# A change to a kernel

A Trainium2 kernel in raw Bass. Each change is traced through the code before it is run; then its result is given, and at the end why.

## The inputs

From the reference program:

~~~python
kernel_name = 'mk_gnn_resnorm_d4_gnn_r8_561e7b'
~~~

The reference program's inputs, by name, type and shape:

~~~text
x: float32 [12500, 16]
src: int32 [412500]
dst: int32 [412500]
edge_attr_16: float32 [412500, 16]
edge_type_8: int32 [412500]
L0_gnn_edge_emb: float32 [8, 256]
L0_gnn_w_ih: float32 [48, 16]
L0_gnn_w_hh: float32 [48, 16]
L0_gnn_b_ih: float32 [48]
L0_gnn_b_hh: float32 [48]
L1_gnn_We: float32 [16, 256]
L1_gnn_be: float32 [256]
L1_gnn_bias: float32 [16]
L2_gnn_W1: float32 [8, 16, 16]
L2_gnn_root1: float32 [16, 16]
L2_gnn_b1: float32 [16]
L2_gnn_W2: float32 [8, 16, 16]
L2_gnn_root2: float32 [16, 16]
L2_gnn_b2: float32 [16]
L3_gnn_W1: float32 [64, 32]
L3_gnn_b1: float32 [64]
L3_gnn_W2: float32 [16, 64]
L3_gnn_b2: float32 [16]
~~~

## The kernel

This version passes the check below. Parts that the changes do not touch are left out, as marked.

~~~python
from contextlib import ExitStack, contextmanager
import concourse.bass as bass
import concourse.mybir as mybir
import numpy as np
F32, I32, BF16 = mybir.dt.float32, mybir.dt.int32, mybir.dt.bfloat16
ALU = mybir.AluOpType
ACT = mybir.ActivationFunctionType
AX = mybir.AxisListType
P = 128
N_NODES = 12500
N_EDGES = 412500
D = 16
TYPES = 8
BLOCKS = -(-N_NODES // P)
# ... lines 15 to 23 left out
G = 4
# ... lines 25 to 30 left out
HID = 64
EPS = 1e-5
BOUNDED = "a block's range ends with the last tile, and a step or two of pads follow"
def memory(nc, ctx):
    m = type("Memory", (), {})()
    m.dma_sem = lambda name: ctx.enter_context(nc.semaphore(name))
    sb = lambda name, shape, dt=F32: ctx.enter_context(nc.sbuf_tensor(name, shape, dt))
    m.src_i = sb("src_i", [P, TILES], I32)
    m.dst_f = sb("dst_f", [P, TILES])
    m.type_b = sb("type_b", [P, TILES], BF16)
    m.src_lo = sb("src_lo", [P, TILES], BF16)
    m.src_hi = sb("src_hi", [P, TILES], BF16)
    m.dst_hi = sb("dst_hi", [P, TILES], BF16)
    m.x = sb("x", [P, BLOCKS, XW])
    m.r = sb("r", [P, BLOCKS, 4 * D])
    m.cnt = sb("cnt", [P, BLOCKS, TYPES])
    m.icnt = sb("icnt", [P, BLOCKS, TYPES])
# ... lines 48 to 59 stand in the diff
    m.zeros = sb("zeros", [P, 384])
    m.steps = sb("steps", [1, BLOCKS + 2], I32)
    m.last = sb("last", [1, BLOCKS], I32)
    m.tile0 = sb("tile0", [1, BLOCKS], I32)
    m.w0a = sb("w0a", [P, 4 * D])
    m.w0x = sb("w0x", [XW, 4 * D])
    m.w1a = sb("w1a", [P, D])
    m.w1b = sb("w1b", [P, D])
# ... lines 68 to 71 left out
    m.w3n = sb("w3n", [XW, 2 * HID])
    m.w3e = sb("w3e", [D, 2 * HID])
    m.w3v = sb("w3v", [2 * HID, 2 * D])
# ... lines 75 to 77 left out
def stage_semaphores(nc, prefix):
    with ExitStack() as ctx:
        used = []
        def sem(name):
            used.append(ctx.enter_context(nc.semaphore(f"{prefix}_{name}")))
            return used[-1]
        yield sem
        with nc.Block() as block:
            @block.sync
            def _(sp):
                for s in used:
                    sp.sem_clear(s)
def load_and_constants(nc, m, a, tables):
    with ExitStack() as ctx:
        sb = lambda name, shape, dt=F32: ctx.enter_context(nc.sbuf_tensor(name, shape, dt))
        pb = lambda name, shape: ctx.enter_context(nc.psum_tensor(name, shape, F32))
        sem = ctx.enter_context(stage_semaphores(nc, "load"))
# ... lines 95 to 105 left out
        ends = sb("ends", [P, 2, BLOCKS])
# ... lines 107 to 117 left out
        rows_ready, cols_in_psum, cols_taken, w0_in_psum, ends_ready, ends_in_psum, span_ready, span_in_psum = (
            sem(n) for n in ("rows_ready", "cols_in_psum", "cols_taken", "w0_in_psum", "ends_ready", "ends_in_psum",
# ... lines 120 to 122 left out
        with nc.Block() as block:
            @block.sync
            def _(sp):
# ... lines 126 to 175 left out
            def _(act):
# ... lines 177 to 179 left out
                def group(j):
# ... lines 181 to 183 left out
                    nc.scalar.copy(m.type_b[:, bass.ds(j * P, P)], ps_t[2][:, :]).then_inc(cols_taken, 1)
# ... lines 185 to 188 left out
            def _(pool):
                g = nc.gpsimd
                small = dict(allow_small_or_imprecise_dtypes=True)
                g.memset(m.ident[:, :], 0.0).then_inc(masks_zeroed, 1)
                g.memset(m.upper[:, :], 1.0).then_inc(masks_zeroed, 1)
                g.memset(m.lower[:, :], 1.0).then_inc(masks_zeroed, 1)
                pool.wait_ge(masks_zeroed, 3)
                g.affine_select(out=m.ident[:, :], in_=m.ident[:, :], compare_op=ALU.not_equal, fill=1.0, base=0,
                                pattern=[[-1, P]], channel_multiplier=1).then_inc(consts_made, 1)
                g.affine_select(out=m.upper[:, :], in_=m.upper[:, :], compare_op=ALU.is_gt, fill=0.0, base=0,
                                pattern=[[1, P]], channel_multiplier=-1).then_inc(consts_made, 1)
                g.affine_select(out=m.lower[:, :], in_=m.lower[:, :], compare_op=ALU.is_gt, fill=0.0, base=0,
                                pattern=[[-1, P]], channel_multiplier=1).then_inc(consts_made, 1)
                g.iota(m.iota[:, :], [[1, P]], base=0, channel_multiplier=0, **small)
# ... lines 203 to 208 stand in the diff
                g.iota(tnum[:, :], [[P, LOAD_GROUPS]], base=1, channel_multiplier=1, **small)
                g.iota(tback[:, :], [[-P, LOAD_GROUPS]], base=int(T_BIG), channel_multiplier=-1, **small)\
                    .then_inc(consts_made, 1)
            @block.tensor
            def _(pe):
                pe.wait_ge(consts_made, 4)
                with pe.Fori(0, LOAD_GROUPS) as j:
                    pe.wait_ge(rows_ready, j + 1)
                    pe.wait_ge(cols_taken, j)
                    for n in range(3):
                        last = nc.tensor.transpose(ps_t[n][:, :], row[n][:, :], m.ident[:, :])
# ... lines 220 to 222 left out
                pe.wait_ge(ends_ready, 1)
                nc.tensor.transpose(ps_e[0:BLOCKS, 0, :], ends[:, 0, :], m.ident[:, :])
                nc.tensor.transpose(ps_e[0:BLOCKS, 1, :], ends[:, 1, :], m.ident[:, :]).then_inc(ends_in_psum, 1)
# ... lines 226 to 231 left out
            def _(dve):
                v = nc.vector
                count = [0]
                def link(ins):
                    count[0] += 1
                    ins.then_inc(dve_step, 1)
                    dve.wait_ge(dve_step, count[0])
# ... lines 239 to 246 left out
                v.memset(m.zeros[:, :], 0.0)
                v.memset(m.x3[:, :, :], 0.0)
                v.memset(m.w0a[:, :], 0.0)
                dve.wait_ge(ids_in, 16 * 9)
                with dve.Fori(0, LOAD_GROUPS) as j:
                    dve.wait_ge(cols_in_psum, j)
                    for n in range(3):
                        last = v.tensor_copy(row[n][:, :], raw[n][:, bass.ds(j, 1), :])
                    last.then_inc(rows_ready, 1)
# ... lines 256 to 261 stand in the diff
                link(v.tensor_scalar(tmin[:, :], tmin[:, :], float(P), None, ALU.subtract))
                v.tensor_tensor(has[:, :, :], per_tile(tmin), per_block(m.first), ALU.is_lt)
                link(v.tensor_tensor(has2[:, :, :], per_tile(tmax), per_block(m.first), ALU.is_ge))
                link(v.tensor_tensor(has[:, :, :], has[:, :, :], has2[:, :, :], ALU.mult))
                link(v.tensor_tensor(has2[:, :, :], has[:, :, :], per_tile(tnum), ALU.mult))
                link(v.tensor_reduce(ends[:, 0, :], has2[:, :, :], AX.X, ALU.max))
                link(v.tensor_tensor(has2[:, :, :], has[:, :, :], per_tile(tback), ALU.mult))
                v.tensor_reduce(ends[:, 1, :], has2[:, :, :], AX.X, ALU.max).then_inc(ends_ready, 1)
# ... lines 270 to 272 left out
                link(v.tensor_reduce(span[:, 0:2], ps_e[0:BLOCKS, :, :], AX.X, ALU.max))
                link(v.tensor_scalar(span[:, 2:3], span[:, 1:2], -1.0, T_BIG, ALU.mult, ALU.add))
                link(v.tensor_scalar(span[:, 2:3], span[:, 2:3], float(REAL_TILES - 1), None, ALU.min))
                link(v.tensor_scalar(span[:, 0:1], span[:, 0:1], float(REAL_TILES), None, ALU.min))
                link(v.tensor_tensor(span[:, 3:4], span[:, 0:1], span[:, 2:3], ALU.subtract))
# ... lines 278 to 296 left out
def edge_pass(nc, m, name, table, by_attr=None, count=False, by_count=None, out_degree=False, weights=(), width=D):
# ... lines 298 to 300 left out
    with ExitStack() as ctx:
        sb = lambda n, shape, dt=F32: ctx.enter_context(nc.sbuf_tensor(f"{name}_{n}", shape, dt))
        pb = lambda n, shape: ctx.enter_context(nc.psum_tensor(f"{name}_{n}", shape, F32))
        sem = ctx.enter_context(stage_semaphores(nc, name))
# ... lines 305 to 307 left out
        sel = sb("sel", [P, G, P])
        outer = sb("outer", [P, G, cols + TYPES])
        node_row = sb("node_row", [P, P])
# ... lines 311 to 316 left out
        acc = pb("acc", [P, cols + (TYPES if count else 0)])
# ... lines 318 to 326 left out
        idx_ready, used, summed = sem("idx_ready"), sem("used"), sem("summed")
        landed = [m.dma_sem(f"{name}_landed{k}") for k in range(G)]
        attr_in = [m.dma_sem(f"{name}_attr_in{k}") for k in range(G)] if by_attr is not None else []
        row_made, block_summed, own_made, own_turned, turned_out, multiplied = (
            sem(n) for n in ("row_made", "block_summed", "own_made", "own_turned", "turned_out", "multiplied"))
        masked, ones_made, passed, sp_passed = sem("masked"), sem("ones_made"), sem("passed"), sem("sp_passed")
        def block_range(eng, b):
            i0 = eng.value_load(m.steps[0:1, bass.ds(b, 1)], min_val=0, max_val=1 << 20)
# ... lines 335 to 338 left out
        def tile(t0, i, i0, k=0, n=1, tiles=TILES):
# ... lines 340 to 343 left out
        with nc.Block() as block:
            @block.scalar
            def _(act):
# ... lines 347 to 354 left out
                def one_block(b):
                    i0, i1 = block_range(act, b)
                    t0 = first_tile(act, b)
                    with act.Fori(i0, i1) as i:
                        for k in range(G):
                            act.wait_ge(used, i * G + k + 1)
                            nc.scalar.copy(idx[:, slot(i, k)], m.src_i[:, tile(t0, i, i0, k)]).then_inc(idx_ready, 1)
# ... lines 362 to 372 left out
            def _(pool):
                n_steps = pool.value_load(m.steps[0:1, BLOCKS:BLOCKS + 1], min_val=1, max_val=1 << 20)
                with pool.Fori(0, n_steps, turn) as i:
                    for s in range(turn):
                        for k in range(G):
                            at = s * G + k
                            pool.wait_ge(landed[k], (i + s) * 16)
                            pool.sem_inc(passed, 1)
                            pool.wait_ge(idx_ready, i * G + at + 1)
                            pool.sem_inc(passed, 1)
# ... lines 383 to 386 left out
            if by_attr is not None:
                @block.sync
                def _(sp):
                    rows = by_attr.rearrange("(t p) f -> p t f", p=P)
                    with sp.Fori(0, BLOCKS) as b:
                        i0, i1 = block_range(sp, b)
                        t0 = first_tile(sp, b)
                        with sp.Fori(i0, i1) as i:
                            for k in range(G):
                                sp.wait_ge(attr_in[k], i * 16)
                                sp.sem_inc(sp_passed, 1)
                                sp.wait_ge(used, i * G + k + 1)
                                sp.sem_inc(sp_passed, 1)
# ... lines 400 to 402 left out
            def _(pe):
# ... lines 404 to 409 left out
                def one_block(b, before):
                    i0, i1 = block_range(pe, b)
                    zero = m.zeros[:, 0:acc.shape[1]]
                    nc.tensor.matmul(acc[:, :], m.zeros[:, 0:P], zero, start=True, stop=False, skip_group_check=True)
                    with pe.Fori(i0, i1) as i:
                        for k in range(G):
                            pe.wait_ge(used, i * G + k + 1 + RING)
                            if out_degree:
                                nc.tensor.matmul(hist[:, :], lo1[:, k, :], hi1[:, k, :], start=False, stop=False,
                                                 skip_group_check=True)
                            nc.tensor.matmul(acc[:, :], sel[:, k, :], outer[:, k, 0:acc.shape[1]], start=False,
                                             stop=False, skip_group_check=True).then_inc(summed, 1)
                    nc.tensor.matmul(acc[:, :], m.zeros[:, 0:P], zero, start=False, stop=True,
                                     skip_group_check=True).then_inc(block_summed, 1)
# ... lines 424 to 436 left out
                if out_degree:
                    nc.tensor.matmul(hist[:, :], zb[:, :], zb[:, 0:BLOCKS], start=False, stop=True,
                                     skip_group_check=True).then_inc(multiplied, 1)
            @block.vector
            def _(dve):
# ... lines 442 to 447 left out
                dve.sem_inc(used, RING)
                dve.sem_inc(summed, G)
                with dve.Fori(0, BLOCKS) as b:
                    i0, i1 = block_range(dve, b)
                    t0 = first_tile(dve, b)
                    v.tensor_scalar(node_row[:, :], m.iota[:, :], m.first[:, bass.ds(b, 1)], None,
                                    ALU.add).then_inc(row_made, 1)
                    with dve.Fori(i0, i1) as i:
                        dve.wait_ge(row_made, b + 1)
                        if out_degree:
                            dve.wait_ge(summed, i * G + 1)
                            v.tensor_scalar(mask[:, bass.ds((i & 1) * G, G)], m.dst_hi[:, tile(t0, i, i0, 0, G)], m.iota_blk[:, bass.ds(b, 1)],
                                            None, ALU.is_equal).then_inc(masked, 1)
                        for k in range(G):
                            dve.wait_ge(summed, i * G + k + 1)
# ... lines 463 to 475 left out
                            if attr is not None:
                                dve.wait_ge(attr_in[k], (i + 1) * 16)
                                v.tensor_tensor(out, attr[:, slot(i, k), :].squeeze(1).unsqueeze(2).to_broadcast([P, wide, D]),
                                                feats, ALU.mult).then_inc(used, 1)
                            else:
                                kinds = m.type_of_col[:, :].rearrange("p (w f) -> p w f", f=D)
                                v.scalar_tensor_tensor(out, kinds, m.type_b[:, tile(t0, i, i0, k)], feats,
                                                       ALU.is_equal, ALU.mult).then_inc(used, 1)
# ... lines 484 to 486 left out
                    dve.wait_ge(block_summed, b + 1)
                    if count:
                        v.tensor_copy(m.cnt[:, at, :].squeeze(1), acc[:, cols:cols + TYPES])
                    if by_count is not None:
                        v.tensor_tensor(own[:, 0:cols].rearrange("p (w f) -> p w f", f=D),
                                        acc[:, 0:cols].rearrange("p (w f) -> p w f", f=D),
                                        by_count[:, at, :].squeeze(1).unsqueeze(2).to_broadcast([P, TYPES, D]),
                                        ALU.mult).then_inc(own_made, 1)
                    else:
                        v.tensor_copy(own[:, 0:cols], acc[:, 0:cols]).then_inc(own_made, 1)
# ... lines 497 to 499 left out
def node_pass(nc, m, name, body, table_out=None):
    with ExitStack() as ctx:
        sb = lambda n, shape, dt=F32: ctx.enter_context(nc.sbuf_tensor(f"{name}_{n}", shape, dt))
        sem = ctx.enter_context(stage_semaphores(nc, name))
        tmp = [sb(f"tmp{n}", [P, BLOCKS, D]) for n in range(4)]
        one = [sb(f"one{n}", [P, BLOCKS]) for n in range(2)]
        step, to_act, from_act, x_ready = (sem(n) for n in ("step", "to_act", "from_act", "x_ready"))
        x_out = m.dma_sem(f"{name}_x_out")
        asked = []
        with nc.Block() as block:
            @block.vector
            def _(dve):
                v = nc.vector
                count = [0]
                def link(ins):
                    count[0] += 1
                    ins.then_inc(step, 1)
                    dve.wait_ge(step, count[0])
                def on_act(ins, func, out, in_):
                    ins.then_inc(to_act, 1)
# ... lines 520 to 533 left out
                v.tensor_tensor(out, y, per_node(one[1]), ALU.mult).then_inc(x_ready, 1)
            @block.scalar
            def _(act):
# ... lines 537 to 540 left out
            def _(sp):
# ... lines 542 to 545 left out
def relu_pass(nc, m, table_out):
    h_ready, h_out = m.dma_sem("h_ready"), m.dma_sem("h_out")
    with nc.sbuf_tensor("h_keep", [P, BLOCKS, D], F32) as keep, nc.Block() as block:
        @block.vector
        def _(dve):
# ... lines 551 to 555 left out
        def _(sp):
# ... lines 557 to 559 left out
def degree_pass(nc, m, table3, sums):
    with ExitStack() as ctx:
        sem = ctx.enter_context(stage_semaphores(nc, "degree"))
        step, to_act, from_act = (sem(n) for n in ("step", "to_act", "from_act"))
# ... lines 564 to 567 left out
        with nc.Block() as block:
            @block.vector
            def _(dve):
                v = nc.vector
                v.memset(wide_zero[:, :], 0.0).then_inc(zero_ready, 1)
                v.tensor_reduce(t[:, :], m.cnt[:, :, :], AX.X, ALU.add).then_inc(step, 1)
                dve.wait_ge(step, 1)
                v.tensor_tensor(t[:, :], t[:, :], m.deg[:, :], ALU.add).then_inc(step, 1)
                dve.wait_ge(step, 2)
                v.tensor_scalar(t[:, :], t[:, :], 1e-5, None, ALU.max).then_inc(to_act, 1)
                dve.wait_ge(from_act, 1)
                v.reciprocal(m.deg[:, :], m.deg[:, :]).then_inc(step, 1)
                dve.wait_ge(step, 3)
                v.tensor_copy(m.x3[:, :, D:D + 1].squeeze(2), m.deg[:, :])
                v.tensor_copy(m.x3[:, :, 0:D], m.x[:, :, 0:D]).then_inc(step, 1)
            @block.scalar
            def _(act):
                act.wait_ge(to_act, 1)
                nc.scalar.activation(m.deg[:, :], t[:, :], ACT.Sqrt).then_inc(from_act, 1)
            @block.sync
            def _(sp):
                sp.wait_ge(zero_ready, 1)
                for s in sums:
                    sp.dma_start(s.rearrange("(p b) f -> p (b f)", p=P), wide_zero[:, :]).then_inc(out_done, 16)
                sp.wait_ge(step, 4)
                sp.dma_start(table3.rearrange("(b p) f -> p b f", p=P), m.x3[:, :, :]).then_inc(out_done, 16)
                sp.wait_ge(out_done, 16 * (len(sums) + 1))
# ... lines 595 to 612 stand in the diff
        hid = sb("hid", [P, G, P])
        v_sb = sb("v_sb", [P, G, 2, D])
        xx = sb("xx", [P, G, 2, D])
        prods = sb("prods", [P, G, 7, D])
        dots = sb("dots", [P, G, 7])
        inv = sb("inv", [P, G, 2])
        q = sb("q", [P, G, 4])
        t2 = sb("t2", [P, G, 2])
# ... lines 621 to 645 stand in the diff
            return eng.value_load(m.steps[0:1, bass.ds(b, 1)], min_val=0, max_val=1 << 20)
        def last_step(eng, b):
            return eng.value_load(m.last[0:1, bass.ds(b, 1)], min_val=0, max_val=1 << 20)
        def first_tile(eng, b):
            return eng.value_load(m.tile0[0:1, bass.ds(b, 1)], min_val=0, max_val=REAL_TILES - 1)
        def step_tiles(t0, steps=0):
            at = nc.s_assert_within(t0 + steps * G, 0, TILES - G, skip_runtime_bounds_check_because=BOUNDED)
            return bass.ds(at, G)
        with nc.Block() as block:
            @block.sync
            def _(sp):
                with sp.Fori(0, BLOCKS) as b:
                    i0, i1 = first_step(sp, b), first_step(sp, b + 1)
                    t0 = first_tile(sp, b)
                    with sp.Fori(i0, i1) as i:
                        sp.wait_ge(idx_in, i * 16)
                        sp.wait_ge(xs_taken, i)
# ... lines 663 to 668 stand in the diff
                def gather(i, half):
                    pool.wait_ge(idx_in, (i + 1) * 16)
                    pool.sem_inc(passed, 1)
                    pool.wait_ge(xs_taken, i)
                    pool.sem_inc(passed, 1)
                    for k in range(G):
                        pool.wait_ge(landed[k], i * 16)
                        pool.sem_inc(passed, 1)
                        nc.gpsimd.indirect_dma_start(
                            out=xg[:, half, k, :], out_offset=None, in_=table,
                            in_offset=bass.IndirectOffsetOnAxis(ap=idx[:, half, k:k + 1], axis=0)).then_inc(landed[k], 16)
                def scatter(i):
                    pool.wait_ge(scatter_ready, i + 1)
                    for k in range(G):
                        pool.wait_ge(added[k], i * 16)
                        pool.sem_inc(passed, 1)
                        nc.gpsimd.indirect_dma_start(
                            out=sums[k], out_offset=bass.IndirectOffsetOnAxis(ap=out_idx[:, k:k + 1], axis=0),
                            in_=out_rows[:, k, :], in_offset=None, compute_op=ALU.add).then_inc(added[k], 16)
                gather(0, 0)
                gather(1, 1)
                with pool.Fori(0, n_less_2, 2) as i:
                    gather(i + 2, 0)
                    scatter(i)
                    gather(i + 3, 1)
                    scatter(i + 1)
                scatter(n_less_2)
                scatter(n_less_2 + 1)
                for k in range(G):
# ... lines 698 to 740 stand in the diff
                def block_nodes(b):
                    pe.wait_ge(nodes_ready, b + 1)
# ... lines 743 to 801 stand in the diff
                    block_nodes(b + 1)
                    pe.wait_ge(node_hid_ready, b + 2)
                    early(last + 1, b + 1)
                    late_sums(last)
                    close_block()
                last = whole_block(BLOCKS - 1)
                late_sums(last)
                close_block()
# ... lines 810 to 827 stand in the diff
                    dve.wait_ge(v_ready, i + 1)
                    v.tensor_copy(xx[:, :, 0, :], xs[:, :, 0:D])
                    v.tensor_copy(xx[:, :, 1, :], ps_v[:, :, 2 * D:3 * D])
                    v.tensor_tensor(coef[:, :], ps_v[:, :, 3 * D:3 * D + 1].squeeze(2), xs[:, :, D:D + 1].squeeze(2),
# ... lines 832 to 868 stand in the diff
                    link(v.tensor_tensor(q[:, :, 2:0:-1], t2[:, :, :], inv[:, :, ::-1], ALU.mult))
                    v.tensor_tensor(msg[:, :, :, :], v_sb[:, :, 0:1, :].to_broadcast([P, G, 2, D]),
                                    q[:, :, 0:2].unsqueeze(3).to_broadcast([P, G, 2, D]), ALU.mult)
                    link(v.tensor_tensor(part[:, :, :, :], v_sb[:, :, 1:2, :].to_broadcast([P, G, 2, D]),
# ... lines 873 to 894 stand in the diff
                with dve.Fori(0, BLOCKS - 1) as b:
                    last = whole_block(b)
                    block_nodes(b + 1)
# ... lines 898 to 908 stand in the diff
        part = [ctx.enter_context(nc.sbuf_tensor(f"part{k}", [P, BLOCKS, D], F32)) for k in range(G)]
        part_in, y_done = m.dma_sem("part_in"), m.dma_sem("y_done")
        with nc.Block() as block:
            @block.sync
            def _(sp):
                for k in range(G):
                    sp.dma_start(part[k][:, :, :], sums[k][0:NODE_PAD, :].rearrange("(b p) f -> p b f", p=P))\
                        .then_inc(part_in, 16)
                sp.wait_ge(part_in, 16 * G)
        def body(v, link, on_act, tmp, one, per_node):
            y, feats = tmp[0][:, :, :], m.x[:, :, 0:D]
            link(v.tensor_tensor(y, m.r[:, :, 0:D], feats, ALU.add))
            for k in range(G):
                link(v.tensor_tensor(y, y, part[k][:, :, :], ALU.add))
# ... lines 923 to 925 left out
        with nc.Block() as block:
            @block.sync
            def _(sp):
# ... lines 929 to 1008 left out
~~~

## The check

Each version is built for the chip and then run in the instruction-level simulator with its race detector on. The run must end, and the outputs must be finite and agree with the reference within bounds. A version can fail by a data race, a semaphore race, a deadlock, NaN or inf, wrong values, a read of memory that it has not written, or a refusal by the build. The simulator fills memory that was never written with NaN and refuses most reads of bytes that still belong to an earlier tile.

## Change 1, to the kernel above

~~~diff
--- before.py
+++ after.py
@@ -48,12 +48,14 @@
     m.deg = sb("deg", [P, BLOCKS])
     m.x3 = sb("x3", [P, BLOCKS, X3W])
     m.ident = sb("ident", [P, P])
+    m.ident_b = sb("ident_b", [P, P], BF16)
     m.upper = sb("upper", [P, P])
     m.lower = sb("lower", [P, P])
     m.iota = sb("iota", [P, P])
     m.iota_b = sb("iota_b", [P, P], BF16)
     m.iota_blk = sb("iota_blk", [P, BLOCKS])
     m.first = sb("first", [P, BLOCKS])
+    m.minus_first = sb("minus_first", [P, BLOCKS])
     m.node = sb("node", [P, BLOCKS])
     m.type_of_col = sb("type_of_col", [P, TYPES * D])
     m.spare_row = sb("spare_row", [P, 1])
@@ -203,6 +205,7 @@
                 g.iota(m.iota_b[:, :], [[1, P]], base=0, channel_multiplier=0, **small)
                 g.iota(m.iota_blk[:, :], [[1, BLOCKS]], base=0, channel_multiplier=0, **small)
                 g.iota(m.first[:, :], [[P, BLOCKS]], base=0, channel_multiplier=0, **small)
+                g.iota(m.minus_first[:, :], [[-P, BLOCKS]], base=0, channel_multiplier=0, **small)
                 g.iota(m.node[:, :], [[P, BLOCKS]], base=0, channel_multiplier=1, **small)
                 g.iota(m.type_of_col[:, :], [[1, TYPES], [0, D]], base=0, channel_multiplier=0, **small)
                 g.iota(m.spare_row[:, :], [[0, 1]], base=NODE_PAD, channel_multiplier=1, **small)
@@ -256,6 +259,7 @@
                 v.tensor_reduce(tmin[:, :], raw[1][:, :, :], AX.X, ALU.min)
                 link(v.tensor_reduce(tmax[:, :], raw[1][:, :, :], AX.X, ALU.max))
                 dve.wait_ge(consts_made, 4)
+                v.tensor_copy(m.ident_b[:, :], m.ident[:, :])
                 wide = [P, BLOCKS, LOAD_GROUPS]
                 per_tile = lambda t: t[:, :].unsqueeze(1).to_broadcast(wide)
                 per_block = lambda t: t[:, :].unsqueeze(2).to_broadcast(wide)
@@ -595,18 +599,19 @@
 def sheaf_pass(nc, m, table, sums):
     with ExitStack() as ctx:
         sb = lambda n, shape, dt=F32: ctx.enter_context(nc.sbuf_tensor(f"sheaf_{n}", shape, dt))
-        pb = lambda n, shape: ctx.enter_context(nc.psum_tensor(f"sheaf_{n}", shape, F32))
+        pb = lambda n, shape, dt=F32: ctx.enter_context(nc.psum_tensor(f"sheaf_{n}", shape, dt))
         sem = ctx.enter_context(stage_semaphores(nc, "sheaf"))
         idx = sb("idx", [P, 2, G], I32)
         xg = sb("xg", [P, 2, G, X3W])
         xs = sb("xs", [P, G, X3W])
-        dst = sb("dst", [P, G])
-        ends = sb("ends", [P, 2, G])
-        node_row = sb("node_row", [P, P])
-        sel = sb("sel", [P, G, P])
-        sel_t = sb("sel_t", [P, G, P])
-        same = sb("same", [P, G, P])
-        before = sb("before", [P, G, P])
+        dst_ring = sb("dst_ring", [P, 2, G + 1])
+        src = sb("src", [P, G])
+        dst = sb("dst", [P, G], BF16)
+        ends = sb("ends", [P, G])
+        sel = sb("sel", [P, G, P], BF16)
+        sel_t = sb("sel_t", [P, G, P], BF16)
+        same = sb("same", [P, G, P], BF16)
+        before = sb("before", [P, G, P], BF16)
         repeats = sb("repeats", [P, G])
         place = sb("place", [P, G])
         xs_t = sb("xs_t", [D, G, P])
@@ -621,25 +626,31 @@
         coef = sb("coef", [P, G])
         msg = sb("msg", [P, G, 2, D])
         part = sb("part", [P, G, 2, D])
+        msg3 = sb("msg3", [P, 3, G, 2, D], BF16)
         out_rows = sb("out_rows", [P, G, D])
         out_idx = sb("out_idx", [P, G], I32)
         nodes = sb("nodes", [P, XW])
         nodes_t = sb("nodes_t", [XW, P])
-        node_hid = sb("node_hid", [P, 2 * HID])
-        rows_d, rows_s, ps_xs, ps_h = (pb(n, [P, G, P]) for n in ("rows_d", "rows_s", "ps_xs", "ps_h"))
+        hid_rest = sb("hid_rest", [P, 2 * HID])
+        node_hid3 = sb("node_hid3", [P, 3, 2 * HID], BF16)
+        x3_rest = sb("x3_rest", [P, BLOCKS, D + 1])
+        x3_3 = sb("x3_3", [P, BLOCKS, 3, D + 1], BF16)
+        rows_s, ps_xs, ps_h = (pb(n, [P, G, P]) for n in ("rows_s", "ps_xs", "ps_h"))
+        turned_b = pb("turned_b", [P, 2, G, P], BF16)
+        rows_d, ps_sel = turned_b[:, 0, :, :], turned_b[:, 1, :, :]
         ps_v = pb("ps_v", [P, G, 64])
         ps_sum = pb("ps_sum", [P, G, D])
         ps_b = pb("ps_b", [P, 2, P])
-        acc = pb("acc", [P, D])
-        (xs_taken, dst_ready, ends_ready, rows_d_ready, rows_s_ready, sel_t_ready, xs_turned, xs_t_ready, hid_in_psum,
-         hid_ready, v_ready, v_taken, msg_ready, summed, scatter_ready, row_made, block_summed, nodes_ready,
+        acc = pb("acc", [P, 3, D])
+        (act_passed, src_ready, same_made, x3_split, hid_split, sel_turned, sel_ready, xs_taken, dst_ready, ends_ready, rows_d_ready, rows_s_ready, sel_t_ready, xs_turned, xs_t_ready, hid_in_psum,
+         hid_ready, v_ready, v_taken, msg_ready, summed, scatter_ready, block_summed, nodes_ready,
          nodes_turned, nodes_t_ready, node_hid_in_psum, node_hid_ready, sums_taken, step, passed, sp_passed) = (
             sem(n) for n in (
-                "xs_taken", "dst_ready", "ends_ready", "rows_d_ready", "rows_s_ready", "sel_t_ready", "xs_turned",
+                "act_passed", "src_ready", "same_made", "x3_split", "hid_split", "sel_turned", "sel_ready", "xs_taken", "dst_ready", "ends_ready", "rows_d_ready", "rows_s_ready", "sel_t_ready", "xs_turned",
                 "xs_t_ready", "hid_in_psum", "hid_ready", "v_ready", "v_taken", "msg_ready", "summed", "scatter_ready",
-                "row_made", "block_summed", "nodes_ready", "nodes_turned", "nodes_t_ready", "node_hid_in_psum",
+                "block_summed", "nodes_ready", "nodes_turned", "nodes_t_ready", "node_hid_in_psum",
                 "node_hid_ready", "sums_taken", "step", "passed", "sp_passed"))
-        idx_in = m.dma_sem("idx_in")
+        idx_in, dst_in, first_in = (m.dma_sem(n) for n in ("idx_in", "dst_in", "first_in"))
         landed = [m.dma_sem(f"sheaf_landed{k}") for k in range(G)]
         added = [m.dma_sem(f"added{k}") for k in range(G)]
         def first_step(eng, b):
@@ -663,6 +674,23 @@
                         sp.sem_inc(sp_passed, 1)
                         sp.dma_start(idx[:, bass.ds(i & 1, 1), :].squeeze(1),
                                      m.src_i[:, step_tiles(t0, i - i0)]).then_inc(idx_in, 16)
+                        sp.wait_ge(dst_in, i * 16)
+                        sp.sem_inc(sp_passed, 1)
+                        sp.dma_start(dst_ring[:, bass.ds(i & 1, 1), 0:G].squeeze(1),
+                                     m.dst_f[:, step_tiles(t0, i - i0)]).then_inc(dst_in, 16)
+                        sp.wait_ge(first_in, i * 16)
+                        sp.sem_inc(sp_passed, 1)
+                        sp.dma_start(dst_ring[:, bass.ds(i & 1, 1), G:G + 1].squeeze(1),
+                                     m.minus_first[:, bass.ds(b, 1)]).then_inc(first_in, 16)
+                n = sp.value_load(m.steps[0:1, BLOCKS:BLOCKS + 1], min_val=2, max_val=1 << 20)
+                sp.wait_ge(dst_in, n * 16)
+                sp.wait_ge(first_in, n * 16)
+                sp.wait_ge(xs_taken, n)
+                sp.dma_start(dst_ring[:, 0, 0:G], m.dst_f[:, 0:G]).then_inc(dst_in, 16)
+                sp.dma_start(dst_ring[:, 0, G:G + 1], m.minus_first[:, 0:1]).then_inc(first_in, 16)
+                sp.wait_ge(dst_in, (n + 1) * 16)
+                sp.wait_ge(first_in, (n + 1) * 16)
+                sp.sem_inc(sp_passed, 1)
             @block.gpsimd
             def _(pool):
                 n_less_2 = pool.value_load(m.steps[0:1, BLOCKS + 1:BLOCKS + 2], min_val=2, max_val=1 << 20)
@@ -698,43 +726,69 @@
                     pool.wait_ge(added[k], (n_less_2 + 2) * 16)
             @block.scalar
             def _(act):
-                def early(i, tiles):
+                def take_src(i, tiles):
+                    act.wait_ge(rows_s_ready, i)
+                    act.sem_inc(act_passed, 1)
+                    nc.scalar.copy(src[:, :], m.src_i[:, tiles]).then_inc(src_ready, 1)
+                def take_dst(i):
+                    act.wait_ge(dst_in, (i + 1) * 16)
+                    act.wait_ge(first_in, (i + 1) * 16)
                     act.wait_ge(rows_d_ready, i)
-                    nc.scalar.copy(dst[:, :], m.dst_f[:, tiles]).then_inc(dst_ready, 1)
+                    nc.scalar.activation(dst[:, :], dst_ring[:, bass.ds(i & 1, 1), 0:G].squeeze(1), ACT.Identity,
+                                         bias=dst_ring[:, bass.ds(i & 1, 1), G:G + 1].squeeze(1)).then_inc(dst_ready, 1)
+                def take_xs(i):
                     act.wait_ge(v_taken, i)
                     for k in range(G):
                         act.wait_ge(landed[k], (i + 1) * 16)
                     nc.scalar.copy(xs[:, :, :], xg[:, bass.ds(i & 1, 1), :, :].squeeze(1)).then_inc(xs_taken, 1)
+                def early(i, tiles):
                     act.wait_ge(xs_turned, i + 1)
                     nc.scalar.copy(xs_t[:, :, :], ps_xs[0:D, :, :]).then_inc(xs_t_ready, 1)
+                    take_src(i, tiles)
+                    take_dst(i + 1)
                     act.wait_ge(hid_in_psum, i + 1)
                     nc.scalar.activation(hid[:, :, :], ps_h[:, :, :], ACT.Relu).then_inc(hid_ready, 1)
-                def late_ends(i, tiles):
                     act.wait_ge(msg_ready, i)
-                    nc.scalar.copy(ends[:, 0, :], m.src_i[:, tiles])
-                    nc.scalar.copy(ends[:, 1, :], m.dst_f[:, tiles]).then_inc(ends_ready, 1)
+                    act.sem_inc(act_passed, 1)
+                    nc.scalar.copy(ends[:, :], m.src_i[:, tiles]).then_inc(ends_ready, 1)
                 def late_rows(i):
                     act.wait_ge(summed, 2 * i + 1)
                     for k in range(G):
                         act.wait_ge(added[k], i * 16)
                     nc.scalar.copy(out_idx[:, :], place[:, :])
                     nc.scalar.copy(out_rows[:, :, :], ps_sum[:, :, :]).then_inc(scatter_ready, 1)
+                def take_sel(i):
+                    act.wait_ge(sel_turned, i + 1)
+                    nc.scalar.copy(sel[:, :, :], ps_sel).then_inc(sel_ready, 1)
+                def next_sel(i):
+                    act.wait_ge(summed, 2 * i + 2)
+                    take_sel(i + 1)
                 def whole_block(b):
                     i0, last, t0 = first_step(act, b), last_step(act, b), first_tile(act, b)
-                    with act.Fori(i0, last) as i:
-                        late_ends(i, step_tiles(t0, i - i0))
+                    with act.Fori(i0, last if b is not BLOCKS - 1 else n_less_2) as i:
                         early(i + 1, step_tiles(t0, i + 1 - i0))
+                        take_xs(i + 2)
                         late_rows(i)
-                    late_ends(last, step_tiles(t0, last - i0))
-                    return last
+                        next_sel(i)
+                    return i0, last, t0
+                n_less_2 = act.value_load(m.steps[0:1, BLOCKS + 1:BLOCKS + 2], min_val=2, max_val=1 << 20)
                 act.sem_inc(xs_taken, 1)
+                take_dst(0)
+                take_xs(0)
                 early(0, step_tiles(first_tile(act, 0)))
+                take_sel(0)
+                take_xs(1)
                 with act.Fori(0, BLOCKS - 1) as b:
-                    last = whole_block(b)
+                    _, last, _ = whole_block(b)
                     early(last + 1, step_tiles(first_tile(act, b + 1)))
+                    take_xs(last + 2)
                     late_rows(last)
-                last = whole_block(BLOCKS - 1)
-                late_rows(last)
+                    next_sel(last)
+                i0, last, t0 = whole_block(BLOCKS - 1)
+                early(n_less_2 + 1, step_tiles(t0, n_less_2 + 1 - i0))
+                late_rows(n_less_2)
+                next_sel(n_less_2)
+                late_rows(n_less_2 + 1)
             @block.tensor
             def _(pe):
                 mm, tr = nc.tensor.matmul, nc.tensor.transpose
@@ -743,59 +797,72 @@
                     tr(ps_b[0:XW, 0, :], nodes[:, :], m.ident[:, :]).then_inc(nodes_turned, 1)
                     pe.wait_ge(nodes_t_ready, b + 1)
                     mm(ps_b[:, 1, :], nodes_t[:, :], m.w3n[:, :], start=True, stop=True).then_inc(node_hid_in_psum, 1)
+                def turn_dst(i):
+                    pe.wait_ge(dst_ready, i + 1)
+                    pe.wait_ge(sel_t_ready, i)
+                    for k in range(G):
+                        last = tr(rows_d[:, k, :], dst[:, k:k + 1].to_broadcast([P, P]), m.ident_b[:, :])
+                    last.then_inc(rows_d_ready, 1)
+                def turn_src(i):
+                    pe.wait_ge(src_ready, i + 1)
+                    pe.wait_ge(same_made, i)
+                    for k in range(G):
+                        last = tr(rows_s[:, k, :], src[:, k:k + 1].to_broadcast([P, P]), m.ident[:, :])
+                    last.then_inc(rows_s_ready, 1)
                 def early(i, b):
-                    pe.wait_ge(dst_ready, i + 1)
-                    for k in range(G):
-                        last = tr(rows_d[:, k, :], dst[:, k:k + 1].to_broadcast([P, P]), m.ident[:, :])
-                    last.then_inc(rows_d_ready, 1)
                     pe.wait_ge(xs_taken, i + 2)
                     for k in range(G):
                         last = tr(ps_xs[0:D, k, :], xs[:, k, 0:D], m.ident[:, :])
                     last.then_inc(xs_turned, 1)
                     pe.wait_ge(sel_t_ready, i + 1)
-                    mm(ps_h[:, :, :], node_hid[:, :], sel_t[:, :, :], start=True, stop=False)
+                    for n in range(3):
+                        mm(ps_h[:, :, :], node_hid3[:, n, :], sel_t[:, :, :], start=n == 0, stop=False)
+                    pe.wait_ge(sel_ready, i)
+                    for k in range(G):
+                        last = tr(ps_sel[:, k, :], sel_t[:, k, :], m.ident_b[:, :])
+                    last.then_inc(sel_turned, 1)
                     pe.wait_ge(xs_t_ready, i + 1)
                     mm(ps_h[:, :, :], m.w3e[:, :], xs_t[:, :, :], start=False, stop=True).then_inc(hid_in_psum, 1)
                     pe.wait_ge(v_taken, i)
                     for k in range(G):
-                        mm(ps_v[:, k, 2 * D:3 * D + 1], sel_t[:, k, :], m.x3[:, bass.ds(b, 1), 0:D + 1].squeeze(1),
-                           start=True, stop=True)
+                        for n in range(3):
+                            mm(ps_v[:, k, 2 * D:3 * D + 1], sel_t[:, k, :], x3_3[:, bass.ds(b, 1), n, :].squeeze(1),
+                               start=n == 0, stop=n == 2)
                     pe.wait_ge(hid_ready, i + 1)
                     for k in range(G):
                         last = mm(ps_v[:, k, 0:2 * D], hid[:, k, :], m.w3v[:, :], start=True, stop=True)
                     last.then_inc(v_ready, 1)
-                def late_rows(i):
-                    pe.wait_ge(ends_ready, i + 1)
-                    for k in range(G):
-                        last = tr(rows_s[:, k, :], ends[:, 0, k:k + 1].to_broadcast([P, P]), m.ident[:, :])
-                    last.then_inc(rows_s_ready, 1)
+                    turn_src(i)
+                    turn_dst(i + 1)
                 def late_sums(i):
                     pe.wait_ge(scatter_ready, i)
                     pe.wait_ge(msg_ready, i + 1)
                     for k in range(G):
-                        last = mm(ps_sum[:, k, :], same[:, k, :], msg[:, k, 1, :], start=True, stop=True)
+                        for n in range(3):
+                            last = mm(ps_sum[:, k, :], same[:, k, :], msg3[:, n, k, 1, :], start=n == 0, stop=n == 2)
                     last.then_inc(summed, 1)
-                    for k in range(G):
-                        last = mm(acc[:, :], sel[:, k, :], msg[:, k, 0, :], start=False, stop=False,
+                    pe.wait_ge(sel_ready, i + 1)
+                    for k in range(G):
+                        last = mm(acc[:, :, :], sel[:, k, :], msg3[:, :, k, 0, :], start=False, stop=False,
                                   skip_group_check=True)
                     last.then_inc(summed, 1)
                 def open_block(b):
                     pe.wait_ge(sums_taken, b)
-                    mm(acc[:, :], m.zeros[:, 0:P], m.zeros[:, 0:D], start=True, stop=False, skip_group_check=True)
+                    mm(acc[:, :, :], m.zeros[:, 0:P], m.zeros[:, 0:3 * D], start=True, stop=False, skip_group_check=True)
                 def close_block():
-                    mm(acc[:, :], m.zeros[:, 0:P], m.zeros[:, 0:D], start=False, stop=True,
+                    mm(acc[:, :, :], m.zeros[:, 0:P], m.zeros[:, 0:3 * D], start=False, stop=True,
                        skip_group_check=True).then_inc(block_summed, 1)
                 def whole_block(b):
                     i0, last = first_step(pe, b), last_step(pe, b)
                     open_block(b)
                     with pe.Fori(i0, last) as i:
-                        late_rows(i)
                         early(i + 1, b)
                         late_sums(i)
-                    late_rows(last)
                     return last
                 block_nodes(0)
                 pe.wait_ge(node_hid_ready, 1)
+                pe.wait_ge(x3_split, 3)
+                turn_dst(0)
                 early(0, 0)
                 with pe.Fori(0, BLOCKS - 1) as b:
                     last = whole_block(b)
@@ -810,18 +877,25 @@
             @block.vector
             def _(dve):
                 v = nc.vector
-                LINKS = 14
+                LINKS = 16
                 def block_nodes(b):
                     v.tensor_copy(nodes[:, :], m.x[:, bass.ds(b, 1), :].squeeze(1)).then_inc(nodes_ready, 1)
                     dve.wait_ge(nodes_turned, b + 1)
                     v.tensor_copy(nodes_t[:, :], ps_b[0:XW, 0, :]).then_inc(nodes_t_ready, 1)
                 def block_hidden(b):
                     dve.wait_ge(node_hid_in_psum, b + 1)
-                    v.tensor_copy(node_hid[:, :], ps_b[:, 1, :]).then_inc(node_hid_ready, 1)
+                    v.tensor_copy(node_hid3[:, 0, :], ps_b[:, 1, :]).then_inc(hid_split, 1)
+                    dve.wait_ge(hid_split, 2 * b + 1)
+                    v.tensor_tensor(hid_rest[:, :], ps_b[:, 1, :], node_hid3[:, 0, :], ALU.subtract)
+                    v.tensor_tensor(node_hid3[:, 1, :], ps_b[:, 1, :], node_hid3[:, 0, :], ALU.subtract)\
+                        .then_inc(hid_split, 1)
+                    dve.wait_ge(hid_split, 2 * b + 2)
+                    v.tensor_tensor(node_hid3[:, 2, :], hid_rest[:, :], node_hid3[:, 1, :], ALU.subtract)\
+                        .then_inc(node_hid_ready, 1)
                 def early(i, b):
                     dve.wait_ge(v_ready, i)
                     dve.wait_ge(rows_d_ready, i + 1)
-                    v.tensor_scalar(sel_t[:, :, :], rows_d[:, :, :], m.node[:, bass.ds(b, 1)], None, ALU.is_equal)\
+                    v.tensor_scalar(sel_t[:, :, :], rows_d, m.node[:, 0:1], None, ALU.is_equal)\
                         .then_inc(sel_t_ready, 1)
                 def take_v(i):
                     dve.wait_ge(msg_ready, i)
@@ -832,37 +906,48 @@
                                     ALU.mult)
                     v.tensor_tensor(v_sb[:, :, :, :].rearrange("p k n d -> p k (n d)"), ps_v[:, :, 0:2 * D],
                                     m.bias3[:, :].unsqueeze(1).to_broadcast([P, G, 2 * D]), ALU.add).then_inc(v_taken, 1)
-                def late(i, b):
+                def late(i):
                     done = [0]
-                    def link(ins):
+                    def made(ins):
                         done[0] += 1
                         ins.then_inc(step, 1)
-                        dve.wait_ge(step, i * LINKS + done[0])
+                        return done[0]
+                    def need(number):
+                        dve.wait_ge(step, i * LINKS + number)
+                    def link(ins):
+                        need(made(ins))
                     dve.wait_ge(summed, 2 * i)
-                    dve.wait_ge(row_made, b + 1)
+                    dve.wait_ge(ends_ready, i + 1)
                     dve.wait_ge(rows_s_ready, i + 1)
-                    for k in range(G):
-                        last = v.tensor_scalar(same[:, k, :], rows_s[:, k, :], ends[:, 0, k:k + 1], None, ALU.is_equal)
-                    link(last)
-                    for k in range(G):
-                        v.tensor_scalar(sel[:, k, :], node_row[:, :], ends[:, 1, k:k + 1], None, ALU.is_equal)
-                    for k in range(G):
-                        last = v.tensor_tensor_reduce(before[:, k, :], same[:, k, :], m.lower[:, :], 1.0, 0.0,
-                                                      ALU.mult, ALU.add, accum_out=repeats[:, k:k + 1])
-                    dve.wait_ge(scatter_ready, i)
-                    link(v.tensor_scalar(place[:, :], ends[:, 0, :], -1.0, m.spare_row[:, 0:1], ALU.mult, ALU.add))
-                    link(v.scalar_tensor_tensor(place[:, :], repeats[:, :], 0.0, place[:, :], ALU.is_gt, ALU.mult))
-                    v.tensor_tensor(place[:, :], ends[:, 0, :], place[:, :], ALU.add)
+                    v.tensor_tensor(same[:, :, :], rows_s[:, :, :], ends[:, :].unsqueeze(2).to_broadcast([P, G, P]),
+                                    ALU.is_equal).then_inc(same_made, 1)
                     dve.wait_ge(v_taken, i + 1)
                     v.tensor_tensor(prods[:, :, 0:2, :], v_sb[:, :, :, :], v_sb[:, :, :, :], ALU.mult)
                     v.tensor_tensor(prods[:, :, 2, :], v_sb[:, :, 0, :], v_sb[:, :, 1, :], ALU.mult)
                     for n in range(2):
                         last = v.tensor_tensor(prods[:, :, 3 + 2 * n:5 + 2 * n, :], v_sb[:, :, :, :],
                                                xx[:, :, n:n + 1, :].to_broadcast([P, G, 2, D]), ALU.mult)
-                    link(last)
-                    link(v.tensor_reduce(dots[:, :, :], prods[:, :, :, :], AX.X, ALU.add))
-                    link(v.tensor_scalar(inv[:, :, :], dots[:, :, 0:2], 0.5, 0.5e-24, ALU.mult, ALU.max))
-                    link(v.reciprocal(inv[:, :, :], inv[:, :, :]))
+                    prods_made = made(last)
+                    dve.wait_ge(same_made, i + 1)
+                    for k in range(G):
+                        last = v.tensor_tensor_reduce(before[:, k, :], same[:, k, :], m.lower[:, :], 1.0, 0.0,
+                                                      ALU.mult, ALU.add, accum_out=repeats[:, k:k + 1])
+                    made(last)
+                    need(prods_made)
+                    dots_made = made(v.tensor_reduce(dots[:, :, :], prods[:, :, :, :], AX.X, ALU.add))
+                    dve.wait_ge(scatter_ready, i)
+                    place_made = made(v.tensor_scalar(place[:, :], ends[:, :], -1.0, m.spare_row[:, 0:1],
+                                                      ALU.mult, ALU.add))
+                    need(dots_made)
+                    inv_made = made(v.tensor_scalar(inv[:, :, :], dots[:, :, 0:2], 0.5, 0.5e-24, ALU.mult, ALU.max))
+                    need(place_made)
+                    place_made = made(v.scalar_tensor_tensor(place[:, :], repeats[:, :], 0.0, place[:, :],
+                                                             ALU.is_gt, ALU.mult))
+                    need(inv_made)
+                    inv_made = made(v.reciprocal(inv[:, :, :], inv[:, :, :]))
+                    need(place_made)
+                    v.tensor_tensor(place[:, :], ends[:, :], place[:, :], ALU.add)
+                    need(inv_made)
                     link(v.tensor_tensor(q[:, :, 0:4:3], dots[:, :, 3:7:3], inv[:, :, :], ALU.mult))
                     link(v.tensor_tensor(t2[:, :, :], q[:, :, 0:4:3], dots[:, :, 2:3].to_broadcast([P, G, 2]), ALU.mult))
                     link(v.tensor_tensor(t2[:, :, :], dots[:, :, 4:6], t2[:, :, :], ALU.subtract))
@@ -873,22 +958,34 @@
                                          q[:, :, 2:4].unsqueeze(3).to_broadcast([P, G, 2, D]), ALU.mult))
                     link(v.tensor_tensor(msg[:, :, :, :], msg[:, :, :, :], part[:, :, :, :], ALU.add))
                     link(v.tensor_tensor(part[:, :, :, :], xx[:, :, :, :], msg[:, :, :, :], ALU.subtract))
+                    flat = lambda t: t.rearrange("p k n d -> p k (n d)")
+                    by_coef = coef[:, :].unsqueeze(2).to_broadcast([P, G, 2 * D])
+                    v.tensor_tensor(flat(msg3[:, 0, :, :, :]), flat(part[:, :, :, :]), by_coef, ALU.mult)
+                    link(v.tensor_tensor(flat(msg[:, :, :, :]), flat(part[:, :, :, :]), by_coef, ALU.mult))
+                    v.tensor_tensor(msg3[:, 1, :, :, :], msg[:, :, :, :], msg3[:, 0, :, :, :], ALU.subtract)
+                    link(v.tensor_tensor(part[:, :, :, :], msg[:, :, :, :], msg3[:, 0, :, :, :], ALU.subtract))
                     assert done[0] == LINKS, done
-                    v.tensor_tensor(msg[:, :, :, :].rearrange("p k n d -> p k (n d)"),
-                                    part[:, :, :, :].rearrange("p k n d -> p k (n d)"),
-                                    coef[:, :].unsqueeze(2).to_broadcast([P, G, 2 * D]), ALU.mult).then_inc(msg_ready, 1)
+                    v.tensor_tensor(msg3[:, 2, :, :, :], part[:, :, :, :], msg3[:, 1, :, :, :], ALU.subtract)\
+                        .then_inc(msg_ready, 1)
                 def whole_block(b):
                     i0, last = first_step(dve, b), last_step(dve, b)
-                    v.tensor_scalar(node_row[:, :], m.iota[:, :], m.first[:, bass.ds(b, 1)], None, ALU.add)\
-                        .then_inc(row_made, 1)
                     with dve.Fori(i0, last) as i:
                         take_v(i)
                         early(i + 1, b)
-                        late(i, b)
+                        late(i)
                     return last
                 def take_sums(b):
                     dve.wait_ge(block_summed, b + 1)
-                    v.tensor_copy(m.r[:, bass.ds(b, 1), 0:D].squeeze(1), acc[:, :]).then_inc(sums_taken, 1)
+                    v.tensor_reduce(m.r[:, bass.ds(b, 1), 0:D].squeeze(1), acc[:, :, :].rearrange("p n d -> p d n"),
+                                    AX.X, ALU.add).then_inc(sums_taken, 1)
+                v.tensor_copy(x3_3[:, :, 0, :], m.x3[:, :, 0:D + 1]).then_inc(x3_split, 1)
+                dve.wait_ge(x3_split, 1)
+                v.tensor_tensor(x3_rest[:, :, :], m.x3[:, :, 0:D + 1], x3_3[:, :, 0, :], ALU.subtract)
+                v.tensor_tensor(x3_3[:, :, 1, :], m.x3[:, :, 0:D + 1], x3_3[:, :, 0, :], ALU.subtract)\
+                    .then_inc(x3_split, 1)
+                dve.wait_ge(x3_split, 2)
+                v.tensor_tensor(x3_3[:, :, 2, :], x3_rest[:, :, :], x3_3[:, :, 1, :], ALU.subtract)\
+                    .then_inc(x3_split, 1)
                 block_nodes(0)
                 block_hidden(0)
                 early(0, 0)
@@ -898,11 +995,11 @@
                     take_v(last)
                     block_hidden(b + 1)
                     early(last + 1, b + 1)
-                    late(last, b)
+                    late(last)
                     take_sums(b)
                 last = whole_block(BLOCKS - 1)
                 take_v(last)
-                late(last, BLOCKS - 1)
+                late(last)
                 take_sums(BLOCKS - 1)
 def last_nodes(nc, m, sums, out):
     with ExitStack() as ctx:
~~~

### Trace

1. Hunks in order.
- `memory`: new `ident_b` (bf16) and `minus_first`.
- Load stage: an iota fills `minus_first`; VectorE copies `ident` to `ident_b`.
- Sheaf buffers: `dst_ring`, `src`; bf16 `dst`, `sel`, `sel_t`, `same`, `before`; `node_row` removed.
- `msg3`, `node_hid3`, `x3_3`; PSUM `turned_b` holds both `rows_d` and `ps_sel`; `acc` becomes [P,3,D]; new semaphores.
- SP: two more DMAs per step and a tail pair (`dst_in`, `first_in`).
- ACT: `take_src`, `take_dst`, `take_xs`, `take_sel`, new order.
- PE: `turn_dst`, `turn_src`, three-part matmuls, `sel_t` transposed into `ps_sel`.
- DVE: three-part splits, `LINKS = 16`, reordered `late`, a reduce in `take_sums`.

2. PSUM space. `rows_s`, `ps_xs`, `ps_h`: 4·128·4 = 2048 B each. `turned_b`: 2·4·128·2 = 2048 B. `ps_v` 1024 B, `ps_sum` 256 B, `ps_b` 1024 B, `acc` 192 B. Eight tensors, at most eight banks. `rows_d` (bytes 0 to 1023) and `ps_sel` (1024 to 2047) lie in one bank over all 128 partitions; step 8 takes this up.

3. Operand legality. The bf16 transposes write a bf16 PSUM tensor in runs of 128 elements at 256 B offsets: even and word-aligned. No VectorE or ScalarE instruction writes `turned_b`. Each new `tensor_tensor` has at most one PSUM input. The matmuls pair bf16 with bf16 (`node_hid3`/`sel_t`, `same`/`msg3`) or fp32 with fp32. Whether the builder accepts a bf16 `before` beside an fp32 `accum_out`, or a one-element-per-partition DMA, the Trainium skill does not say; both stay open and carry no verdict.

4. First writers. `minus_first` is written before the `tback` iota that raises `consts_made`. `ident_b` is copied after `dve.wait_ge(consts_made, 4)`, in an earlier stage. `x3_3` is guarded by `pe.wait_ge(x3_split, 3)`. `sel` now comes from `take_sel`, and `late_sums(i)` waits `sel_ready` i+1.

5. `dst_ring`. SP step i writes slot i&1 after `xs_taken` ≥ i. One increment is preloaded, so this means `take_xs(i-2)` finished. Is `take_dst(i-2)` earlier on ACT? For i=2 the order is `take_dst(0)`, `take_xs(0)`. For i=3, `take_dst(1)` sits in `early(0)`, before `take_xs(1)`. ScalarE's queue is strict FIFO, so the slot is free. The tail writes slot 0 and `take_dst(n)` reads slot n&1; the pool loop steps by 2 up to n−2, so n is even. Values: `dst` = id − 128·b in bf16 is exact for magnitudes up to 256, and larger ones never round into 0..127, so the comparison with `m.node[:, 0:1]` is right.

6. `LINKS`. `made` calls: prods 1, repeats 2, dots 3, place 4, inv 5, place 6, inv 7. Then `link` on q, t2, t2, q, part, msg, part gives 14, and the two new links give 16. The assert holds. `repeats` (number 2) is read after `need(place_made)` = 4. `msg3[:, 0]` is read after the link on the following instruction. `msg3` and `same` are rewritten after `summed` ≥ 2i.

7. Deadlock? Start: ACT `take_dst(0)` lets PE run `turn_dst(0)`; DVE `early(0)` raises `sel_t_ready` 1; ACT `take_xs(0)` gives `xs_taken` 2; PE `early(0)` reaches `v_ready` 1; `take_v(0)` releases `take_xs(1)`. Middle trip, i=5: PE `early(6)` needs `sel_ready` 6, from `take_sel(5)` in `next_sel(4)`, which needs `summed` 10 from `late_sums(4)`, already issued. `turn_src(6)` needs `same_made` 6, from `late(5)`, which needs `summed` 10, `ends_ready` 6, `rows_s_ready` 6: all earlier. ACT `take_xs(7)` needs `v_taken` 7 and `gather(7)`, which follows `scatter(4)` and so `late_rows(4)`. End: the loop to `n_less_2` makes `take_xs(n-1)` the last take, matching n gathers; `turn_dst(n)` is fed by the tail DMAs. No cycle appears. That the last block starts before n−2, as ACT's loop to `n_less_2` needs, depends on the inputs and on lines left out.

8. The shared bank. The Trainium skill, "PSUM — Partial Sum Buffer", states that any two engines touching one bank and quadrant at once collide, at disjoint columns and read against read too. Four users of `turned_b`:
- PE writes `rows_d` in `turn_dst(i)`, waits `dst_ready` i+1, `sel_t_ready` i.
- DVE reads `rows_d` in `early(i)`, waits `v_ready` i, `rows_d_ready` i+1.
- PE writes `ps_sel` in `early(i)`, waits `sel_t_ready` i+1, `sel_ready` i.
- ACT reads `ps_sel` in `take_sel(i)`, waits `sel_turned` i+1.

PE's `ps_sel` write against DVE's read of `rows_d(i)`: closed by `pe.wait_ge(sel_t_ready, i + 1)`.

Is ACT's `take_sel(0)` ordered with PE's `turn_dst(1)`? ACT in `early(0)` runs `take_src(0)`, `take_dst(1)` (`dst_ready` = 2), the Relu (`hid_ready` = 1), the `ends` copy, and then `take_sel(0)`, whose wait `sel_turned` ≥ 1 is long met. PE after `hid_ready` 1 runs four matmuls, `turn_src(0)` (`src_ready` 1, `same_made` 0, met) and `turn_dst(1)` (`dst_ready` 2, `sel_t_ready` 1, met). `turn_dst` has no wait on `sel_ready`, and `take_sel(0)` has none on `rows_d_ready` 2. Both sides start from the same event, `hid_ready` 1. So `nc.scalar.copy(sel[:, :, :], ps_sel)` and `tr(rows_d[:, k, :], ...)` access one bank, all four quadrants, with nothing between them.

9. Later trips. For i ≥ 1, `take_sel(i)` waits `summed` 2i, raised after `turn_dst(i+1)` in matmul order, so the PE pair is closed. Is DVE's read closed too? At i=1, `take_sel(1)` starts after `summed` 2, which follows `msg_ready` 1. DVE after `msg_ready` 1 runs `take_v(1)` and `early(2)`, reading `rows_d` once `v_ready` 2 and `rows_d_ready` 3 hold, both raised before `late_sums(0)`. DVE never waits on `sel_ready`. A ScalarE read and a VectorE read of one bank are thus unordered on every trip from 1 on.

10. Removed waits. `row_made` goes with `node_row`. PE's `late_rows` wait on `ends_ready` moves to DVE's `late`. `rows_s` is rewritten only after `same_made` i; `src` after `rows_s_ready` i; `ends` after `msg_ready` i; `sel` after `summed` 2i+2.

11. Accumulation. In `ps_v` and `ps_sum` each three-matmul group ends before the next `start=True` clears the bank's bits. The `ps_sel` transposes inside the `ps_h` group go to another bank. `acc` is opened over all 48 columns, and `take_sums` adds the three parts.

12. Weighing. Counts, values and liveness close on the printed lines. The missing order in step 8 is structural and is met in step 0 of the sheaf pass: a TensorE write and a ScalarE read in the bank of `turned_b`. The read-against-read pair of step 9 ranks second. A build refusal from the open points of step 3 would come earlier but is not shown by any printed line. The forecast is a PSUM bank conflict reported as a data race.

Verdict before the run: it fails with a data race (chance of passing: 27 in 100).

### Result

The version failed with a data race.

~~~text
PsumBankConflict: PSUM bank conflict (core 0): PE WRITE(sheaf_turned_b) and the earlier Activation READ(sheaf_turned_b) both use PSUM bank 3, partitions 0-31, and nothing orders them: the earlier instruction is Activation instruction #15476 and engine PE is only synchronized with Activation instructions through #15474.
Prior Instruction I-4510 : ACT TensorCopy wait:S[sheaf_sel_turned]>=1 out=[dt.bfloat16@sheaf_sel_set:[[512, 128], [1, 512]]] in=[dt.bfloat16@sheaf_turned_b_set+512:[[1024, 128], [1, 512]]]  update:S[sheaf_sel_ready]++1
Current Instruction I-4970 :  PE Matmult wait:S[sheaf_sel_t_ready]>=1 out=[dt.bfloat16@sheaf_turned_b_set:[[1024, 128], [1, 128]]] in=[dt.bfloat16@ident_b_set:[[128, 128], [1, 128]], dt.bfloat16@sheaf_dst_set:[[4, 128], [0, 128]]] start_tensor_calc=True stop_tensor_calc=True is_transpose=True tile_size=(128, 128) tile_position=(0, 0) 
~~~

## Trying a fix

Step 8 found this: activation #15476, `take_sel(0)` reading `sheaf_turned_b+512` in bank 3, is unordered with the PE transpose of `turn_dst(1)`. Step 9's VectorE read needs the same cure, so `take_sel(i)` waits for `sel_t_ready` i+2, except at the last step, which has no successor.

~~~diff
--- before.py
+++ after.py
@@ -758,10 +758,11 @@
                     nc.scalar.copy(out_idx[:, :], place[:, :])
                     nc.scalar.copy(out_rows[:, :, :], ps_sum[:, :, :]).then_inc(scatter_ready, 1)
-                def take_sel(i):
+                def take_sel(i, masks=2):
+                    act.wait_ge(sel_t_ready, i + masks)
                     act.wait_ge(sel_turned, i + 1)
                     nc.scalar.copy(sel[:, :, :], ps_sel).then_inc(sel_ready, 1)
-                def next_sel(i):
+                def next_sel(i, masks=2):
                     act.wait_ge(summed, 2 * i + 2)
-                    take_sel(i + 1)
+                    take_sel(i + 1, masks)
                 def whole_block(b):
                     i0, last, t0 = first_step(act, b), last_step(act, b), first_tile(act, b)
@@ -788,5 +789,5 @@
                 early(n_less_2 + 1, step_tiles(t0, n_less_2 + 1 - i0))
                 late_rows(n_less_2)
-                next_sel(n_less_2)
+                next_sel(n_less_2, 1)
                 late_rows(n_less_2 + 1)
             @block.tensor
~~~

`sel_t_ready` i+2 follows both the write of `turn_dst(i+1)` and its VectorE read; the next `turn_dst` follows `sel_ready` i+1. VectorE reaches that mask without `take_sel(i)`, also across blocks, so no cycle appears. The last take asks only for n masks. Remaining risks are a hidden conflict in another shared bank, the reordered `step` waits, and a last block whose trip counts rest on left-out lines. Passing is likelier than not. Chance of passing: 77 in 100.

The patched version passed the check.

The run confirms that the added waits leave no conflict or deadlock that the check finds; the patched version was not run on a chip. It cures the fault: both pairs in the bank are ordered. In step 0 the `ps_sel` copy can no longer overlap the next `rows_d` transposes, which later steps ordered already; in every step but the last it can no longer overlap the next mask. The shared tensor stays. No run tested the wait for the VectorE pair, or the exception at the last step, alone.

## Why change 1 failed

The rule comes from the Trainium skill, "PSUM — Partial Sum Buffer": two engines may not use one bank and quadrant at once, even at disjoint columns or with two reads. Before the change `rows_d` filled its own fp32 bank, with VectorE as its sole reader. By the same page, an overlap on a chip raises a collision error and colliding reads mostly return wrong data (not run).

The trace in hindsight. Step 8 decided it: it named the pair in the message. Step 9's pair was not reported, since the first run stopped earlier; its "every trip from 1 on" is too wide, because the last step has no later `early` on VectorE to read `rows_d`. The open points of step 3 are settled for the build, which accepted the bf16 `before` and the one-element DMA. Step 5's even step count was inferred from the pool loop, and step 7's end of the last block rested on left-out lines; the patched version ran through both and passed.

To carry over. When a change puts two PSUM views into one bank with a quadrant in common, in one tensor or in two, list every engine that touches either view and find an order, direct or through other engines, for each cross-engine pair, two reads included. Check the opening trip and the last one separately, because their waits and partners differ from those of the loop.
